# A change to a kernel

A Trainium2 kernel in raw Bass. Each change is traced through the code before it is run; then its result is given, and at the end why.

## The inputs

From the reference program:

~~~python
kernel_name = 'mk_adaln_d1_jaxref_r8_8dd2cb'
~~~

The reference program's inputs, by name, type and shape:

~~~text
L0_attn_feature: float32 [32, 256, 128]
L0_attn_wq_w: float32 [128, 128]
L0_attn_wq_b: float32 [128]
L0_attn_w2_w: float32 [128]
L0_attn_w2_b: float32 [1]
L0_attn_ln_g: float32 [128]
L0_attn_ln_b: float32 [128]
L0_ffn_router_w: float32 [128, 8]
L0_ffn_router_b: float32 [8]
L0_ffn_W1: float32 [8, 128, 512]
L0_ffn_b1: float32 [8, 512]
L0_ffn_W2: float32 [8, 512, 128]
L0_ffn_b2: float32 [8, 128]
L0_c: float32 [32, 128]
L0_wmod: float32 [128, 768]
~~~

## The kernel

This version passes the check below. Parts that the changes do not touch are left out, as marked.

~~~python
from contextlib import ExitStack
import concourse.bass as bass
from concourse import mybir
F32 = mybir.dt.float32
I32 = mybir.dt.int32
U32 = mybir.dt.uint32
ALU = mybir.AluOpType
ACT = mybir.ActivationFunctionType
AX = mybir.AxisListType
B, T, D = 32, 256, 128
W = 64
TB = 16
NBLK = T // TB
NSLOT = W // TB
G, GB = 4, B // 4
E, F = 8, 512
FC = F // 128
TOK = B * TB
NTOK = B * T
NROWT = NBLK * G
NSCAN = NBLK - NSLOT
LN_EPS = 1e-5
NFIRST = B // 4
MASKED = -1e37
TAKEN = -3e38
Q32 = 32
BY_QUADRANT = [g * GB + b8 for b8 in range(GB) for g in range(G)]
BY_QUADRANT_KEYS = [(g * GB + b8, k) for b8 in range(GB) for k in range(2) for g in range(G)]
CHUNKS = ((0, 6, 56), (6, 4, 42), (10, 3, 32), (13, 3, 32))
TILE0 = [sum(c[2] for c in CHUNKS[:n]) for n in range(len(CHUNKS))]
NTILES = sum(c[2] for c in CHUNKS)
MAXB = max(c[1] for c in CHUNKS)
MAXR = G * MAXB
MAXT = max(c[2] for c in CHUNKS)
RING = 8
LEAD = 5
WRING = 4
for _blk0, _nb, _nt in CHUNKS:
    assert _nt >= 2 * G * _nb + E - 1
SEGMENTS = ((0, 3, None, 0, None), (3, 7, 0, 14, None), (7, 10, 1, 14, 0), (10, 12, 2, 16, 1))
TAIL = ((3, 32, (10, 11, 12)),)
TICKS = 21
STEP0 = 2
NEXT_Q = STEP0 + 8
STREAMS = {}
def _streams():
# ... lines 47 to 49 left out
    for key, c, k, times in plan:
        STREAMS[key] = (c, k, times, tile, tuple(uses), tuple(w_uses))
# ... lines 52 to 59 left out
    for key, c, k, times in plan:
        WORD0[key] = word
        PACK.setdefault(c, (word, packed(k), k * times // packed(k)))
        word += k * times // packed(k)
    return word
def ring_uses(k, q, ring=RING):
    return (k - q + ring - 1) // ring
OUT, HIDDEN, RELU, OUTPUT, DONE = 1, 2, 3, 4, 5
def packed(k):
    return min(k // 2, 8)
CHUNK_USES = {}
WORD0, PACK = {}, {}
NWORDS = _streams()
def adaln_block_kernel(nc, feature, wq_w, wq_b, w2_w, w2_b, ln_g, ln_b, router_w, router_b,
                       W1, b1, W2, b2, c, wmod, out):
    h2_dram = nc.dram_tensor("h2_dram", [NTOK, D], F32, kind="Internal").ap()
    y_dram = nc.dram_tensor("y_dram", [1 + 2 * NTOK + 128 * NTILES + RING, D], F32, kind="Internal").ap()
    with ExitStack() as ctx:
        def sb(name, shape, dtype=F32):
            return ctx.enter_context(nc.sbuf_tensor(name, shape, dtype))
        def sem(name):
            return ctx.enter_context(nc.semaphore(name))
        ps_h = ctx.enter_context(nc.psum_tensor("ps_h", [128, 2, 512], F32))
        ps_y = ctx.enter_context(nc.psum_tensor("ps_y", [128, 512], F32))
        ps_x = ctx.enter_context(nc.psum_tensor("ps_x", [128, 512], F32))
        ps_wide = ctx.enter_context(nc.psum_tensor("ps_wide", [128, 1024], F32))
        ps_scan = ctx.enter_context(nc.psum_tensor("ps_scan", [128, 512], F32))
        ps_epi = ctx.enter_context(nc.psum_tensor("ps_epi", [128, 512], F32))
# ... lines 88 to 90 left out
        w2_sb = sb("w2_sb", [128, E, FC, D])
# ... lines 92 to 146 left out
        ones = sb("ones", [128, 128])
# ... lines 148 to 172 left out
        experts = sb("experts", [128, NWORDS], U32)
# ... lines 174 to 178 left out
        hid = sb("hid", [128, 2, FC, 128])
        y_out = sb("y_out", [128, RING, D])
# ... lines 181 to 184 left out
        b2_sb = sb("b2_sb", [128, E, D])
# ... lines 186 to 219 left out
        s_router = sem("s_router")
# ... lines 221 to 287 left out
        s_rank = sem("s_rank")
        s_hi = sem("s_hi")
        s_oh = sem("s_oh")
        s_tab = sem("s_tab")
        s_tabs = sem("s_tabs")
        s_xg = [sem(f"s_xg{q}") for q in range(RING)]
        s_xTp = sem("s_xTp")
        s_xT = sem("s_xT")
        s_w1c = [sem(f"s_w1c{q}") for q in range(WRING)]
        s_b2z = sem("s_b2z")
        s_h1 = sem("s_h1")
        s_hid = sem("s_hid")
        s_y = sem("s_y")
        s_yo = sem("s_yo")
        s_give = [sem(f"s_give{q}") for q in range(RING)]
        s_yc = [sem(f"s_yc{b}") for b in range(2)]
        s_cmb = sem("s_cmb")
        s_res = sem("s_res")
        s_out = [sem(f"s_out{b}") for b in range(2)]
        block = ctx.enter_context(nc.Block())
        def wait_apart(eng, semaphore, value):
            value = value if isinstance(value, int) else eng.snap(value)
            eng.wait_ge(s_const, 1)
            eng.wait_ge(semaphore, value)
        def load_rows(eng, n):
            eng.dma_start(rows_in[n % 4], feature[4 * n:4 * (n + 1)].rearrange("b (h p) d -> p (b h) d", p=128)
                          ).then_inc(s_x2[n % 4], 16)
        def norm_banks(n):
            return (ps_x, ps_y) if n % 2 == 0 else (ps_scan, ps_epi)
        @block.sync
        def _(sp):
# ... lines 319 to 324 left out
            sp.dma_start(wqb_col[:, :], wq_b.rearrange("(d a) -> d a", a=1)).then_inc(s_attn_w, 16)
            sp.dma_start(w2_col[:, :], w2_w.rearrange("(d a) -> d a", a=1)).then_inc(s_attn_w, 16)
            sp.dma_start(w2b_col[:, :], w2_b.rearrange("(d a) -> d a", a=1).to_broadcast([128, 1])
                         ).then_inc(s_attn_w, 16)
            sp.dma_start(lng_bc, ln_g.rearrange("(a d) -> a d", a=1).to_broadcast([128, D])).then_inc(s_attn_w, 16)
            sp.dma_start(lnb_bc, ln_b.rearrange("(a d) -> a d", a=1).to_broadcast([128, D])).then_inc(s_attn_w, 16)
            sp.dma_start(rw_sb[:, :], router_w).then_inc(s_router, 16)
            sp.dma_start(rb_sb[:, :], router_b.rearrange("(a e) -> a e", a=1).to_broadcast([128, E])
                         ).then_inc(s_router, 16)
            sp.wait_ge(s_b2z, 1)
            sp.dma_start(b2_sb[0:1, :, :], b2.rearrange("(a e) d -> a e d", a=1)).then_inc(s_router, 16)
            for b in range(B):
                g, b8 = b // GB, b % GB
                sp.dma_start(x_sb[TB * b8:TB * (b8 + 1), :, g, :],
                             feature[b].rearrange("(k t) d -> t k d", t=TB)).then_inc(s_x, 16)
            for n in range(4, NFIRST):
                sp.wait_ge(s_xt1, n - 3)
                load_rows(sp, n)
            for e in range(E):
                sp.dma_start(w2_sb[:, e, :, :], W2[e].rearrange("(c p) d -> p c d", p=128)).then_inc(s_w2, 16)
            def store_values(s):
                slot = s % NSLOT
                sp.wait_ge(s_v, 2 * s + 2)
                for g in range(G):
                    row = Q32 * g + TB * (slot % 2)
                    sp.dma_start(ring_rows[row:row + TB, slot // 2, :, :],
                                 v_rows[Q32 * g:Q32 * g + TB, :, :]).then_inc(s_ring, 16)
            def store_h2(blk):
                sp.wait_ge(s_h2r, blk + 1)
                sp.dma_start(h2_dram[TOK * blk:TOK * (blk + 1), :].rearrange("(g p) d -> p g d", p=128),
                             h2_row[:, :, :]).then_inc(s_h2st, 16)
            def load_results(blk):
                b = blk % 2
                for n, (blk0, _, _) in enumerate(CHUNKS):
                    if blk == blk0:
                        for q in range(RING):
                            sp.wait_ge(s_give[q], 16 * CHUNK_USES[n][q] + 16)
                if blk >= 2:
                    sp.wait_ge(s_out[b], 16 * G * (blk // 2))
                else:
                    sp.wait_ge(s_shift, 1)
                for k in range(2):
                    rows = 1 + k * NTOK + TOK * blk
                    sp.dma_start(yc[:, b, k, :, :],
                                 y_dram[rows:rows + TOK, :].rearrange("(g p) d -> p g d", p=128)
                                 ).then_inc(s_yc[b], 16)
            def store_result(blk):
                sp.wait_ge(s_res, blk + 1)
                for g in range(G):
                    sp.dma_start(out[GB * g:GB * (g + 1), TB * blk:TB * (blk + 1), :],
                                 yc[:, blk % 2, 0, g, :]).then_inc(s_out[blk % 2], 16)
            def rows_stored(blocks):
                sp.wait_ge(s_ring, 16 * G * blocks + ROWS0)
                sp.sem_inc(s_rows, 1)
            w_taken_by = [None] * WRING
            w_word = [None]
            def load_weights(key, n):
                chunk, k, _, tile0, _, _ = STREAMS[key]
                m = packed(k)
                if n % m == 0:
                    at = WORD0[key] + n // m
                    w_word[0] = sp.value_load(experts[0:1, at:at + 1], min_val=0, max_val=8 ** m - 1)
                q = n % k % WRING
                if w_taken_by[q] is not None:
                    sp.wait_ge(s_h1, w_taken_by[q] + 1 + SEED2)
                w_taken_by[q] = tile0 + n
                e = w_word[0] // 8 ** (n % m) % 8
                sp.dma_start(w1_cur[:, q, :], W1[bass.ds(e, 1), :, :].rearrange("a d f -> d (a f)")
                             ).then_inc(s_w1c[q], 16)
            def begin_weights(key):
                sp.wait_ge(s_tabs, STREAMS[key][0] + 1)
                for n in range(WLEAD):
                    load_weights(key, n)
# ... lines 398 to 400 left out
            for n_seg, (s0, s1, chunk, k, comb) in enumerate(SEGMENTS):
# ... lines 402 to 404 left out
                for s in range(s0, s1):
                    first = None if comb is None else CHUNKS[comb][0] + 2 * (s - s0)
                    if first is not None:
                        load_results(first)
                        load_results(first + 1)
                    for t in range(TICKS):
                        n = (s - s0) * k + t + WLEAD
                        if key and t < k and n < (s1 - s0) * k:
                            load_weights(key, n)
                        if first is not None and t == 10:
                            store_result(first)
                        if t == 15:
                            store_h2(s + NSLOT - 1)
                    if first is not None:
                        store_result(first + 1)
                    store_values(s)
                    rows_stored(s + 1)
            store_h2(NBLK - 1)
            for n_tail in range(len(TAIL)):
                key = ("tail", n_tail)
                begin_weights(key)
                for n in range(WLEAD, STREAMS[key][1]):
                    load_weights(key, n)
            rest = range(TAIL[0][2][0], NBLK)
            for blk in rest[:2]:
                load_results(blk)
            for blk in rest:
                store_result(blk)
                if blk + 2 in rest:
                    load_results(blk + 2)
            sp.wait_ge(s_ring, 16 * G * NSCAN + ROWS0)
            sp.wait_ge(s_h2st, 16 * NBLK + SEED)
            for b in range(2):
                sp.wait_ge(s_out[b], 16 * G * (NBLK // 2))
            for q in range(RING):
                sp.wait_ge(s_give[q], 16 * CHUNK_USES[len(CHUNKS) - 1][q] + 16)
        @block.gpsimd
        def _(pool):
            n = [0]
            def order(ins):
                ins.then_inc(s_pool, 1)
                n[0] += 1
                pool.wait_ge(s_pool, n[0])
            order(pool.memset(ident[:, :], 0.0))
            order(pool.affine_select(out=ident[:, :], in_=ident[:, :], compare_op=ALU.not_equal, fill=1.0,
                                     base=0, pattern=[[-1, 128]], channel_multiplier=1))
            pool.sem_inc(s_ident, 1)
            pool.memset(b2_sb[:, :, :], 0.0).then_inc(s_b2z, 1)
            order(pool.memset(mask[:, :, :], 0.0))
            order(pool.memset(below[:, :], 1.0))
            order(pool.memset(diag[:, :], 0.0))
            order(pool.memset(unit[:, :], 0.0))
            order(pool.memset(q_blk[:, :, :], 0.0))
            order(pool.memset(r_pad[:, 0:TB, :], 0.0))
            order(pool.memset(r_pad[:, TB, :], 1.0))
            order(pool.memset(coef_bd[:, :, :, :], 0.0))
            order(pool.memset(own_g[:, :], 0.0))
# ... lines 462 to 511 left out
            for q in range(RING):
                row = 1 + 2 * NTOK + 128 * NTILES + q
                pool.dma_start(y_dram[row:row + 1, :], y_out[0:1, q, :]).then_inc(s_give[q], 16)
            def rstd_of(n_th):
                pool.wait_ge(s_mvv, n_th * G)
                pool.tensor_tensor(rstd[:, :], mv[:, :, 1], eps_t[:, 0:G], ALU.add).then_inc(s_var, 1)
                pool.tensor_tensor(nmean[:, :], mv[:, :, 0], minus1[:, :], ALU.mult).then_inc(s_var, 1)
                pool.wait_ge(s_var, 3 * n_th - 1)
                pool.tensor_tensor(rstd[:, :], rstd[:, :], mhalf[:, 0:G], ALU.pow).then_inc(s_var, 1)
                pool.wait_ge(s_var, 3 * n_th)
                pool.tensor_tensor(nmr[:, :], nmean[:, :], rstd[:, :], ALU.mult).then_inc(s_rs, 1)
            taken_by = [None] * RING
            def gather(key, n):
                chunk, k, _, tile0, _, _ = STREAMS[key]
                blk0, nb, _ = CHUNKS[chunk]
                q = n % k % RING
                if taken_by[q] is not None:
                    pool.wait_ge(s_xTp, taken_by[q] + 1)
                taken_by[q] = tile0 + n
                pool.indirect_dma_start(xg[:, q, :], None, h2_dram[0:TOK * (blk0 + nb), :],
                                        bass.IndirectOffsetOnAxis(take_row[:, tile0 + n:tile0 + n + 1], 0)
                                        ).then_inc(s_xg[q], 16)
            def scatter(key, n):
                _, k, _, tile0, _, _ = STREAMS[key]
                q = n % k % RING
                pool.wait_ge(s_yo, tile0 + n + 1 + SEED2)
                pool.indirect_dma_start(y_dram, bass.IndirectOffsetOnAxis(give_row[:, tile0 + n:tile0 + n + 1], 0),
                                        y_out[:, q, :], None).then_inc(s_give[q], 16)
            def begin(key):
                pool.wait_ge(s_tabs, STREAMS[key][0] + 1)
                blk0, nb, _ = CHUNKS[STREAMS[key][0]]
                pool.wait_ge(s_h2st, 16 * (blk0 + nb) + SEED)
                for n in range(LEAD):
                    gather(key, n)
            def body(blk, key, it):
                k, times = STREAMS[key][1:3] if key else (0, 0)
                for t in range(TICKS if blk is not None else k + DONE + 1):
                    if blk is not None and t == 1:
                        rstd_of(2 * blk + 1)
                    if blk is not None and t == EPI_NORM - 1:
                        rstd_of(2 * blk + 2)
                    if t < k and it * k + t + LEAD < k * times:
                        gather(key, it * k + t + LEAD)
                    if 0 <= t - DONE < k:
                        scatter(key, it * k + t - DONE)
# ... lines 557 to 569 left out
        def _(act):
# ... lines 571 to 588 left out
            def tanh_values(blk, slot, done):
                wait_apart(act, s_yT, blk + SEED)
                wait_apart(act, s_vT, done)
                act.activation(gate_T[:, :].rearrange("p (b t) -> p b t", t=TB),
                               ring_T[:, :, bass.ds(slot * TB, TB)], ACT.Tanh).then_inc(s_tanh, 1)
            def scale_attn(blk, groups):
                if 0 in groups:
                    act.wait_ge(s_rs, 2 * blk + 1)
                for g in groups:
                    act.activation(z_sb[:, g, :], ps_epi[:, D * g:D * (g + 1)], ACT.Identity,
                                   scale=rstd[:, g:g + 1], bias=nmr[:, g:g + 1]).then_inc(s_z, 1)
            def normalise(blk, g):
                if g == 0:
                    wait_apart(act, s_rs, 2 * blk + 2)
                act.activation(z_sb[:, g, :], x_sb[:, blk, g, :], ACT.Identity,
                               scale=rstd[:, g:g + 1], bias=nmr[:, g:g + 1]).then_inc(s_xn, 1)
            def h2_cols(blk):
                act.wait_ge(s_h2ps, blk + 1)
                act.activation(h2_T[:, :], ps_epi[:, :], ACT.Copy).then_inc(s_h2, 1)
            def top_exp(blk):
                act.wait_ge(s_rt, blk * N_RT + RT_DTOP)
                act.activation(etop, dtop, ACT.Exp).then_inc(s_etop, 1)
            def queries_out(s):
                act.wait_ge(s_q_ps, s + 1)
                act.activation(q_blk[:, :, 0:TB], ps_scan[:, :].rearrange("p (b t) -> p b t", t=TB), ACT.Identity,
                               scale=w2_col[:, 0:1], bias=wqb_w2[:, 0:1]).then_inc(s_q, 1)
            def window_exp(s):
                act.wait_ge(s_cen, s + 1)
                act.activation(prob[:, :, :], score[:, :, :], ACT.Exp).then_inc(s_p, 1)
            def zero_exp(s):
                act.activation(z_zero, m_old, ACT.Exp, scale=-1.0, bias=w2b_col[:, 0:1]).then_inc(s_ez, 1)
            def old_rows(s):
                act.wait_ge(s_o_ps, s + 1 + SEED)
                act.activation(o_rows[:, :, :], ps_wide[:, :].rearrange("p (b d) -> p b d", d=D),
                               ACT.Copy).then_inc(s_o, 1)
            def values_out(s, half):
                act.wait_ge(s_v_ps, 2 * s + 1 + half)
                if half == 0:
                    act.wait_ge(s_ring, 16 * G * s + ROWS0)
                act.activation(v_rows[:, 4 * half:4 * half + 4, :],
                               ps_wide[:, 512 * half:512 * (half + 1)].rearrange("p (b d) -> p b d", d=D),
                               ACT.Copy).then_inc(s_v, 1)
            def step_exp(s, j):
                act.wait_ge(s_max, s * TB + j + 1)
                act.activation(wgt[:, j, 0:j + 1], cross[:, 0:j + 1, j], ACT.Exp,
                               bias=neg_max[:, j:j + 1]).then_inc(s_e, 1)
            def tile_cols(n, i):
                act.wait_ge(s_xTp, n + i + 1)
                act.wait_ge(s_h1, n + i + 1)
                act.activation(x_T[:, i % 2, :], ps_x[:, 0:128], ACT.Copy).then_inc(s_xT, 1)
            def relu(n, i, e):
                act.wait_ge(s_h1, n + i + 1 + SEED2)
                act.wait_ge(s_y, n + i + 1)
                for f in range(FC):
                    m = act.activation(hid[:, i % 2, f, :], ps_h[:, i % 2, 128 * f:128 * (f + 1)], ACT.Relu,
                                       bias=b1_sb[:, e, f:f + 1])
                m.then_inc(s_hid, 1)
            def tile_out(n, i, used):
                act.wait_ge(s_y, n + i + 1 + SEED2)
                act.wait_ge(s_give[i % RING], 16 * used + 16)
                act.activation(y_out[:, i % RING, :], ps_y[:, 0:128], ACT.Copy).then_inc(s_yo, 1)
            def body(s, blk, done, scan, key, it, n):
                k = STREAMS[key][1] if key else 0
                m = packed(k)
                words = [act.value_load(experts[0:1, bass.ds(it * (k // m) + WORD0[key] + w, 1)], min_val=0,
                                        max_val=8 ** m - 1) for w in range(k // m)] if k else []
                for t in range(TICKS if blk is not None else k + DONE + 1):
                    if scan:
                        if STEP0 <= t < STEP0 + TB:
                            step_exp(s, t - STEP0)
                    i = t - DONE
                    if 0 <= i < k:
                        tile_out(n, i, STREAMS[key][4][i % RING] + it * ring_uses(k, i % RING) + i // RING)
                    if scan:
                        if t == STEP0 + 2:
                            old_rows(s)
                        if t == NEXT_Q:
                            queries_out(s + 1)
                    if blk is not None:
                        if t == STEP0 + TB:
                            top_exp(blk)
                            if done is not None:
                                tanh_values(blk + 1, (blk + 1) % NSLOT, done)
                        if t in (STEP0, STEP0 + 1):
                            scale_attn(blk, range(2 * (t - STEP0), 2 * (t - STEP0) + 2))
                        if EPI_NORM <= t < EPI_NORM + G:
                            normalise(blk, t - EPI_NORM)
                        if t == EPI_LOGITS:
                            h2_cols(blk)
                    if scan and t == STEP0 + TB:
                        window_exp(s + 1)
                        zero_exp(s + 1)
                        for half in range(2):
                            values_out(s, half)
                    if 0 <= t - OUT < k:
                        tile_cols(n, t - OUT)
                    i = t - RELU
                    if 0 <= i < k:
                        relu(n, i, words[i // m] // 8 ** (i % m) % 8)
# ... lines 688 to 701 left out
            for n in range(len(TAIL)):
                key = ("tail", n)
                act.wait_ge(s_tabs, STREAMS[key][0] + 1)
                body(None, None, None, False, key, 0, STREAMS[key][3])
        @block.tensor
        def _(pe):
# ... lines 708 to 723 left out
            def transpose_groups(dst, src, sem_done):
                for g in range(G):
                    m = pe.transpose(dst[:, 128 * g:128 * (g + 1)], src[:, 128 * g:128 * (g + 1)], ident[:, :])
                m.then_inc(sem_done, 1)
# ... lines 728 to 737 left out
            for half in range(2):
                if half:
                    pe.wait_ge(s_ring, 1)
                else:
                    pe.wait_ge(s_vT, SEED2)
                    pe.wait_ge(s_pro, PRO_GATES)
                for b in range(B):
# ... lines 745 to 748 left out
            def y_to_rows(blk):
                pe.wait_ge(s_yT, blk + 1 + SEED)
                transpose_groups(ps_epi, y_T, s_ytok)
            def h2_to_cols(blk):
                pe.wait_ge(s_h2r, blk + 1)
                for g in range(G):
                    m = pe.transpose(ps_epi[:, 128 * g:128 * (g + 1)], h2_row[:, g, :], ident[:, :])
                m.then_inc(s_h2ps, 1)
            def logits(blk):
                pe.wait_ge(s_h2, blk + 1)
                for g in range(G):
                    m = pe.matmul(ps_epi[:, E * g:E * (g + 1)], h2_T[:, 128 * g:128 * (g + 1)], rw_sb[:, :],
                                  start=True, stop=True)
                m.then_inc(s_lg, 1)
            def queries(s):
                pe.wait_ge(s_r, s * N_R + SEED)
                pe.matmul(ps_scan[:, :], wq_sb[:, :], h_T[:, (s + NSLOT) % NBLK, :], start=True,
                          stop=True).then_inc(s_q_ps, 1)
            def scores(s):
                pe.wait_ge(s_q, s + 1)
                wait_apart(pe, s_vT, 2 * s + SEED2)
                for b in BY_QUADRANT:
                    g, b8 = b // GB, b % GB
                    m = pe.matmul(ps_scan[Q32 * g:Q32 * (g + 1), W * b8:W * (b8 + 1)], q_blk[:, b, :],
                                  ring_T[:, b, :], start=True, stop=True)
                m.then_inc(s_s_ps, 1)
            def cross_scores(s):
                wait_apart(pe, s_pT, s + 1)
                for b, k in BY_QUADRANT_KEYS:
                        g, b8 = b // GB, b % GB
                        quad = slice(Q32 * g, Q32 * (g + 1))
                        m = pe.matmul(ps_scan[quad, TB * b8:TB * (b8 + 1)], s_T[quad, b8, k, :],
                                      prob_T[quad, b8, k, 0:TB], start=(k == 0), stop=(k == 1))
                m.then_inc(s_r_ps, 1)
            def weigh_old(s):
                wait_apart(pe, s_rows, s + 1)
                for b, k in BY_QUADRANT_KEYS:
                        g, b8 = b // GB, b % GB
                        quad = slice(Q32 * g, Q32 * (g + 1))
                        m = pe.matmul(ps_wide[quad, D * b8:D * (b8 + 1)], prob_T[quad, b8, k, :],
                                      ring_rows[quad, k, b8, :], start=(k == 0), stop=(k == 1))
                m.then_inc(s_o_ps, 1)
            def values_cols(s):
                for half in range(2):
                    wait_apart(pe, s_coef, 2 * s + 1 + half)
                    if half == 0:
                        pe.wait_ge(s_o, s + 1)
                    for b8 in range(4 * half, 4 * half + 4):
                        at = 512 * half + G * TB * (b8 % 4)
                        m = pe.matmul(ps_wide[:, at:at + G * TB], o_rows[:, b8, :],
                                      coef_bd[:, b8, :, 0:TB], start=True, stop=True)
                    m.then_inc(s_vT_ps, 1)
            def values_rows(s, half):
                for b8 in range(4 * half, 4 * half + 4):
                    m = pe.matmul(ps_wide[:, D * b8:D * (b8 + 1)], coef_bd[:, b8, :, :], o_rows[:, b8, :],
                                  start=True, stop=True)
                m.then_inc(s_v_ps, 1)
            def route(n):
# ... lines 807 to 810 left out
                pe.matmul(ps_epi[:, 256:256 + E * nr], ones[:, :], pick[:, 0:nr, :], start=True,
                          stop=True).then_inc(s_rank, 1)
                for m in range(2 * t0, 2 * (t0 + nr)):
                    q, c, r = m // 4, m // 2 % 2, m % 2
# ... lines 815 to 817 left out
                pe.wait_ge(s_tabs, n + 1)
            def tile_transpose(n, i, used):
                pe.wait_ge(s_xg[i % RING], 16 * used + 16)
                pe.wait_ge(s_xT, n + i + 1)
                pe.transpose(ps_x[:, 0:128], xg[:, i % RING, :], ident[:, :]).then_inc(s_xTp, 1)
            def tile_hidden(n, i, used):
                pe.wait_ge(s_xT, n + i + 1 + SEED)
                pe.wait_ge(s_w1c[i % WRING], 16 * used + 16)
                pe.wait_ge(s_hid, n + i + 1)
                for f in range(FC):
                    m = pe.matmul(ps_h[:, i % 2, 128 * f:128 * (f + 1)], w1_cur[:, i % WRING, 128 * f:128 * (f + 1)],
                                  x_T[:, i % 2, :], start=True, stop=True)
                m.then_inc(s_h1, 1)
            def tile_output(n, i, e):
                pe.wait_ge(s_hid, n + i + 1 + SEED2)
                pe.wait_ge(s_yo, n + i + SEED2)
                for f in range(FC):
                    pe.matmul(ps_y[:, 0:128], hid[:, i % 2, f, :], w2_sb[:, e, f, :], start=(f == 0), stop=False)
                pe.matmul(ps_y[:, 0:128], ones[:, :], b2_sb[:, e, :], start=False, stop=True).then_inc(s_y, 1)
            pe.wait_ge(s_attn_w, 16 * 6)
            pe.wait_ge(s_router, 16 * 3)
            pe.wait_ge(s_w2, 16 * E)
            def body(s, blk, scan, key, it, n):
                k = STREAMS[key][1] if key else 0
                m = packed(k)
                words = [pe.value_load(experts[0:1, bass.ds(it * (k // m) + WORD0[key] + w, 1)], min_val=0,
                                       max_val=8 ** m - 1) for w in range(k // m)] if k else []
                for t in range(TICKS if blk is not None else k + DONE + 1):
                    if scan:
                        if t == 1:
                            cross_scores(s)
                            weigh_old(s)
                        if t == NEXT_Q:
                            queries(s + 1)
                        if t == STEP0 + TB:
                            values_cols(s)
                            scores(s + 1)
                            for half in range(2):
                                values_rows(s, half)
                    if blk is not None:
                        if t == 0:
                            if scan:
                                pe.wait_ge(s_cen, s + 1)
                            y_to_rows(blk)
                        if t == EPI_COLS:
                            h2_to_cols(blk)
                        if t == EPI_LOGITS:
                            logits(blk)
                    i = t - HIDDEN
                    if 0 <= i < k:
                        tile_hidden(n, i, STREAMS[key][5][i % WRING] + it * ring_uses(k, i % WRING, WRING)
                                    + i // WRING)
                    i = t - OUTPUT
                    if 0 <= i < k:
                        tile_output(n, i, words[i // m] // 8 ** (i % m) % 8)
                    if t < k:
                        tile_transpose(n, t, STREAMS[key][4][t % RING] + it * ring_uses(k, t % RING) + t // RING)
# ... lines 875 to 891 left out
        def _(dve):
            n = [0]
            def order(ins):
                ins.then_inc(s_pro, 1)
                n[0] += 1
                dve.wait_ge(s_pro, n[0])
# ... lines 898 to 923 left out
            def first_stats(k):
                dve.wait_ge(s_x2[k % 4], 16 * (k // 4 + 1))
                for i in range(8):
                    m = dve.bn_stats(st_all[:, 8 * k + i, :], rows_in[k % 4][:, i, :])
                m.then_inc(s_st1, 1)
                dve.wait_ge(s_st1, k + 1)
                for i in range(8):
                    m = dve.bn_aggr(mv_all[:, 8 * k + i, :], st_all[:, 8 * k + i, :])
                m.then_inc(s_mv1, 1)
            def first_scale(k):
                dve.wait_ge(s_rstd1, 2 * k + 2)
                for i in range(8):
                    n_th = 8 * k + i
                    m = dve.tensor_scalar(rows_in[k % 4][:, i, :], rows_in[k % 4][:, i, :], mv_all[:, n_th, 0:1],
                                          rstd_all[:, n_th:n_th + 1], ALU.subtract, ALU.mult)
                m.then_inc(s_xn1, 1)
            first_stats(0)
            first_stats(1)
            def clip(dst, src):
                order(dve.tensor_copy(ga_sb, src))
                order(dve.scalar_tensor_tensor(ga_abs, ga_sb, -1.0, ga_sb, ALU.mult, ALU.max))
                order(dve.tensor_scalar(ga_abs, ga_abs, 0.25, None, ALU.max))
                order(dve.tensor_scalar(ga_sgn, ga_sb, 0.0, 2.0, ALU.is_ge, ALU.mult))
                order(dve.scalar_tensor_tensor(dst, ga_sgn, -1.0, ga_abs, ALU.add, ALU.mult))
# ... lines 948 to 975 left out
            def gate_h(blk):
                dve.wait_ge(s_tanh, blk + 1)
                dve.scalar_tensor_tensor(y_T[:, :], gate_T[:, :], 1.0, h_T[:, blk, :], ALU.add,
                                         ALU.mult).then_inc(s_yT, 1)
            def norm_stats(src, n_th):
                for g in range(G):
                    m = dve.bn_stats(stats[:, g, :], src(g))
                m.then_inc(s_st, 1)
                dve.wait_ge(s_st, n_th)
                dve.tensor_copy(idle[:, :], stats[:, G - 1, 0:1])
                for g in range(G):
                    dve.bn_aggr(mv[:, g, :], stats[:, g, :]).then_inc(s_mvv, 1)
            def stats_attn(blk):
                dve.wait_ge(s_ytok, blk + 1)
                norm_stats(lambda g: ps_epi[:, D * g:D * (g + 1)], blk + 1)
            def epilogue(p, blk):
                if p % 2:
                    return
                g = (p - P_SCALE) % 8 // 2
                if P_SCALE <= p < P_SCALE + 8:
                    dve.wait_ge(s_z, G * blk + g + 1)
                    dve.tensor_tensor(z_sb[:, g, :], z_sb[:, g, :], g_scale[:, g, :], ALU.mult).then_inc(s_zg, 1)
                g = p % 8 // 2
                if P_RES <= p < P_RES + 8:
                    dve.wait_ge(s_zg, G * blk + g + 1)
                    dve.tensor_tensor(x_sb[:, blk, g, :], z_sb[:, g, :], x_sb[:, blk, g, :], ALU.add).then_inc(s_x1, 1)
                if P_STATS <= p < P_STATS + 8:
                    wait_apart(dve, s_x1, G * blk + g + 1)
                    dve.bn_stats(stats[:, g, :], x_sb[:, blk, g, :]).then_inc(s_st2, 1)
                if P_AGGR <= p < P_AGGR + 8:
                    if g == 0:
                        dve.wait_ge(s_st2, G * blk + G)
                        dve.tensor_copy(idle[:, :], stats[:, G - 1, 0:1])
                    dve.bn_aggr(mv[:, g, :], stats[:, g, :]).then_inc(s_mvv, 1)
                g = (p - P_MOD) % 8 // 2
                if P_MOD <= p < P_MOD + 8:
                    dve.wait_ge(s_xn, G * blk + g + 1)
                    dve.tensor_tensor(z_sb[:, g, :], z_sb[:, g, :], cb_row[:, g, :], ALU.mult).then_inc(s_h2a, 1)
                if P_SHIFT <= p < P_SHIFT + 8:
                    if g == 0:
                        dve.wait_ge(s_h2st, 16 * blk + SEED)
                    dve.wait_ge(s_h2a, G * blk + g + 1)
                    m = dve.tensor_tensor(h2_row[:, g, :], z_sb[:, g, :], sb_row[:, g, :], ALU.add)
                    if g == G - 1:
                        m.then_inc(s_h2r, 1)
            def over_e(v):
                return v.unsqueeze(2).to_broadcast([128, G, E])
            def over_g(v):
                return v.unsqueeze(1).to_broadcast([128, G, E])
            def route_a(blk):
                k = [0]
                def step(ins):
                    ins.then_inc(s_rt, 1)
                    k[0] += 1
                    dve.wait_ge(s_rt, blk * N_RT + k[0])
# ... lines 1031 to 1046 left out
            def route_b(blk):
                k = [RT_DTOP]
                def step(ins, last=False):
                    ins.then_inc(s_rt, 1)
                    k[0] += 1
                    if not last:
                        dve.wait_ge(s_rt, blk * N_RT + k[0])
# ... lines 1054 to 1060 left out
            def route(n):
# ... lines 1062 to 1066 left out
                def step(ins):
                    ins.then_inc(s_route, 1)
                    n_route[0] += 1
                    dve.wait_ge(s_route, n_route[0])
# ... lines 1071 to 1117 left out
                in_words = exp_f[:, 0:nt].rearrange("p (w i) -> p w i", i=m)
                step(dve.tensor_tensor(in_words, in_words, pow8[:, 0:m].unsqueeze(1).to_broadcast([128, words, m]),
                                       ALU.mult))
                step(dve.tensor_reduce(word_f[:, 0:words], in_words, AX.X, ALU.add))
                step(dve.tensor_copy(experts[:, word0:word0 + words], word_f[:, 0:words]))
                dve.wait_ge(s_tab, 2 * (t0 + nr))
                number, less, second, empty, away = (tab[:, k, 0:nt] for k in range(5))
                step(dve.tensor_copy(number, ps_epi[:, 0:nt]))
                step(dve.tensor_scalar(less, number, -1.0, 0.0, ALU.add, ALU.max))
                step(dve.tensor_scalar(second, number, float(NTOK), -float(NTOK), ALU.is_gt, ALU.mult))
                step(dve.tensor_tensor(take_row[:, tiles], less, second, ALU.add))
                step(dve.tensor_scalar(empty, number, 0.0, 128.0 * TILE0[n], ALU.is_equal, ALU.mult))
                step(dve.tensor_tensor(less, number, empty, ALU.add))
                step(dve.tensor_scalar(second, number, 0.0, None, ALU.is_equal))
                step(dve.tensor_tensor(away, second, spare[:, 0:nt], ALU.mult))
                dve.tensor_tensor(give_row[:, tiles], away, less, ALU.add).then_inc(s_tabs, 1)
                dve.wait_ge(s_tabs, n + 1)
            def combine(i, blk, b, half):
                g = i % G
                y1, y2 = yc[:, b, 0, g, :], yc[:, b, 1, g, :]
                if i == 0:
                    dve.wait_ge(s_yc[b], 32 * half + 32)
                if i >= G:
                    dve.wait_ge(s_cmb, 15 * blk + i - G + 1)
                if i < G:
                    dve.tensor_scalar(y1, y1, g1_all[:, bass.ds(blk * G + g, 1)], None, ALU.mult).then_inc(s_cmb, 1)
                elif i < 2 * G:
                    dve.scalar_tensor_tensor(y1, y2, g2_all[:, bass.ds(blk * G + g, 1)], y1, ALU.mult,
                                             ALU.add).then_inc(s_cmb, 1)
                elif i < 3 * G:
                    dve.tensor_tensor(y1, y1, g_ffn[:, g, :], ALU.mult).then_inc(s_cmb, 1)
                else:
                    m = dve.tensor_tensor(y1, y1, x_sb[:, blk, g, :], ALU.add)
                    m.then_inc(s_cmb if i < 4 * G - 1 else s_res, 1)
            def window_max(s):
                dve.wait_ge(s_s_ps, s + 1)
# ... lines 1154 to 1166 left out
            def window_sum(s):
                dve.wait_ge(s_p, s + SEED + 1)
                dve.wait_ge(s_o_ps, s + SEED)
                dve.transpose(prob_T[:, :, :, :].rearrange("p b k i -> p (b k) i"),
                              prob[:, :, :].rearrange("p b (k c) -> p (b k) c", c=Q32)).then_inc(s_pT, 1)
                dve.tensor_scalar(m_rel, m_old, w2b_col[:, 0:1], None, ALU.subtract).then_inc(s_sm, 1)
                dve.wait_ge(s_sm, s * N_SM + 4)
                dve.tensor_tensor(tmp_d[:, :, :], diag[:, :].unsqueeze(2).to_broadcast([128, TB, GB]),
                                  m_rel.unsqueeze(1).to_broadcast([128, TB, GB]), ALU.mult).then_inc(s_sm, 1)
                dve.tensor_reduce(z_part, prob[:, :, :], AX.X, ALU.add).then_inc(s_sm, 1)
                dve.wait_ge(s_sm, s * N_SM + 6)
                dve.wait_ge(s_ez, s + 1)
                dve.tensor_tensor(r_pad[:, TB, 0:GB], z_part, z_zero, ALU.add).then_inc(s_sm, 1)
            def build_system(s):
                dve.wait_ge(s_r_ps, s + 1)
                r_v = ps_scan[:, 0:GB * TB].rearrange("p (b j) -> p j b", j=TB)
                dve.tensor_tensor(tmp_r[:, :, :], r_v, below[:, :].unsqueeze(2).to_broadcast([128, TB, GB]),
                                  ALU.mult).then_inc(s_r, 1)
                dve.wait_ge(s_r, s * N_R + SEED + 1)
                dve.wait_ge(s_sm, (s + 1) * N_SM)
                dve.tensor_tensor(r_pad[:, 0:TB, 0:GB], tmp_r[:, :, :], tmp_d[:, :, :], ALU.add).then_inc(s_r, 1)
                dve.wait_ge(s_r, s * N_R + SEED + 2)
                dve.transpose(cross[:, :, :], r_pad[:, :, :]).then_inc(s_r, 1)
                dve.wait_ge(s_r, s * N_R + SEED + 3)
                dve.tensor_copy(cross[:, 0:TB, TB], cross[:, TB, 0:TB]).then_inc(s_cross, 1)
            def step_max(s, j):
                if j == 0:
                    dve.wait_ge(s_cross, s + 1)
                else:
                    dve.wait_ge(s_col, s * TB + j)
                dve.tensor_reduce(neg_max[:, j:j + 1], cross[:, 0:j + 1, j], AX.X, ALU.max,
                                  negate=True).then_inc(s_max, 1)
            def step_mix(s, j, place):
                dve.wait_ge(s_e, s * TB + j + 1)
                if j:
                    dve.wait_ge(s_row, s * TB + j)
                dve.scalar_tensor_tensor(prod[:, TB, 0:j + 1], wgt[:, j, 0:j + 1], 1.0, cross[:, 0:j + 1, TB],
                                         ALU.mult, ALU.mult, accum_out=col[:, TB:TB + 1]).then_inc(s_zsum, 1)
                dve.tensor_tensor(prod[:, 0:TB, 0:j + 1], cross[:, 0:j + 1, 0:TB].rearrange("p l i -> p i l"),
                                  wgt[:, j, 0:j + 1].unsqueeze(1).to_broadcast([128, TB, j + 1]),
                                  ALU.mult).then_inc(s_prod, 1)
                dve.wait_ge(s_zsum, s * TB + j + 1)
                dve.reciprocal(z_inv, col[:, TB:TB + 1]).then_inc(s_sum, 1)
                place(4 * j + 1)
                dve.wait_ge(s_prod, s * TB + j + 1)
                dve.tensor_reduce(col[:, 0:TB], prod[:, 0:TB, 0:j + 1], AX.X, ALU.add).then_inc(s_sum, 1)
                place(4 * j + 2)
                dve.wait_ge(s_sum, 2 * (s * TB + j + 1))
                dve.tensor_scalar(cross[:, j, 0:TB + 1], col[:, :], z_inv, None, ALU.mult).then_inc(s_col, 1)
                place(4 * j + 3)
            def step_row(s, j):
                dve.scalar_tensor_tensor(cross[:, 0:j + 1, j], wgt[:, j, 0:j + 1], z_inv,
                                         unit[:, TB - 1 - j:TB], ALU.mult, ALU.mult).then_inc(s_row, 1)
            def coefficients(s):
                dve.wait_ge(s_row, s * TB + TB)
                dve.transpose(coef[:, :, :], cross[:, 0:TB, :]).then_inc(s_coef_T, 1)
                dve.wait_ge(s_coef_T, s + 1)
                for half in range(2):
                    some = slice(4 * half, 4 * half + 4)
                    dve.tensor_tensor(coef_bd[:, some, :, 0:TB].rearrange("p b g l -> p g b l"),
                                      coef[:, :, some].rearrange("p l b -> p b l").unsqueeze(1).to_broadcast(
                                          [128, G, 4, TB]),
                                      own_g[:, :].unsqueeze(2).unsqueeze(3).to_broadcast([128, G, 4, TB]),
                                      ALU.mult).then_inc(s_coef, 1)
            def values_cols(s, half):
                wait_apart(dve, s_vT_ps, 2 * s + 1 + half)
                some = slice(4 * half, 4 * half + 4)
                dve.tensor_copy(ring_T[:, :, bass.ds((s % NSLOT) * TB, TB)].rearrange(
                                    "p (g b) t -> p g b t", g=G)[:, :, some, :],
                                ps_wide[:, 512 * half:512 * half + 4 * G * TB].rearrange(
                                    "p (b g t) -> p g b t", g=G, t=TB)
                                ).then_inc(s_vT, 1)
            dve.wait_ge(s_router, 16 * 3)
            dve.wait_ge(s_const, 1)
            dve.wait_ge(s_shift, 1)
            def body(s, blk, scan, key, it, n, comb, more=True):
                k = STREAMS[key][1] if key else 0
                def place(p):
                    if blk is not None and p < 4 * TB:
                        epilogue(p, blk)
                    if p % 2 and p // 32 < len(comb):
                        combine(p % 32 // 2, *comb[p // 32])
                for t in range(TICKS if blk is not None else k + DONE):
                    j = t - STEP0
                    if scan and t == 1:
                        window_sum(s)
                    if blk is not None and t == 1:
                        stats_attn(blk)
                    if scan and t == 1:
                        build_system(s)
                    if scan and 0 <= j < TB:
                        step_max(s, j)
                        if j:
                            step_row(s, j - 1)
                        place(4 * j)
                        step_mix(s, j, place)
                    elif j >= 0 and not scan:
                        for p in range(4):
                            place(4 * j + p)
                    if scan and j == TB:
                        dve.wait_ge(s_col, s * TB + TB)
                        step_row(s, TB - 1)
                        coefficients(s)
                    if blk is not None and j == TB:
                        route_a(blk)
                    if scan and j == TB:
                        values_cols(s, 0)
                        values_cols(s, 1)
                    if blk is not None and j == TB:
                        route_b(blk)
                        if more:
                            gate_h(blk + 1)
                    if scan and j == TB:
                        window_max(s + 1)
            gate_h(0)
# ... lines 1282 to 1304 left out
SEED = 1
SEED2 = 2
WLEAD = 3
ROWS0 = 2
PRO_SILU, PRO_CT, PRO_GATES = 3, 4, 19
RT_DTOP, N_RT = 13, 16
N_SM, N_R = 7, 3
EPI_NORM = STEP0 + 8
EPI_COLS = STEP0 + 14
EPI_LOGITS = STEP0 + 15
P_SCALE, P_RES, P_STATS, P_AGGR, P_MOD, P_SHIFT = 4, 8, 16, 24, 40, 48
_INS = ['L0_attn_feature', 'L0_attn_wq_w', 'L0_attn_wq_b', 'L0_attn_w2_w', 'L0_attn_w2_b', 'L0_attn_ln_g',
        'L0_attn_ln_b', 'L0_ffn_router_w', 'L0_ffn_router_b', 'L0_ffn_W1', 'L0_ffn_b1', 'L0_ffn_W2',
        'L0_ffn_b2', 'L0_c', 'L0_wmod']
_OUTS = [((32, 256, 128), 'float32')]
def kernel(**inputs):
# ... lines 1321 to 1326 left out
    for name in _INS:
        a = _np.ascontiguousarray(inputs[name])
        arrays[f"in_{name}_dram"] = a
        args.append(nc.dram_tensor(f"in_{name}_dram", a.shape, _mybir.dt.from_np(a.dtype), kind="ExternalInput").ap())
    for i, (shape, dtype) in enumerate(_OUTS):
        dt = _mybir.dt.from_np(_np.dtype(dtype))
        args.append(nc.dram_tensor(f"out_{i}_dram", shape, dt, kind="ExternalOutput").ap())
# ... lines 1334 to 1338 left out
~~~

## The check

Each version is built for the chip and then run in the instruction-level simulator with its race detector on. The run must end, and the outputs must be finite and agree with the reference within bounds. A version can fail by a data race, a semaphore race, a deadlock, NaN or inf, wrong values, a read of memory that it has not written, or a refusal by the build. The simulator fills memory that was never written with NaN and refuses most reads of bytes that still belong to an earlier tile.

## Change 1, to the kernel above

~~~diff
--- before.py
+++ after.py
@@ -294,7 +294,6 @@
         s_xTp = sem("s_xTp")
         s_xT = sem("s_xT")
         s_w1c = [sem(f"s_w1c{q}") for q in range(WRING)]
-        s_b2z = sem("s_b2z")
         s_h1 = sem("s_h1")
         s_hid = sem("s_hid")
         s_y = sem("s_y")
@@ -331,8 +330,8 @@
             sp.dma_start(rw_sb[:, :], router_w).then_inc(s_router, 16)
             sp.dma_start(rb_sb[:, :], router_b.rearrange("(a e) -> a e", a=1).to_broadcast([128, E])
                          ).then_inc(s_router, 16)
-            sp.wait_ge(s_b2z, 1)
-            sp.dma_start(b2_sb[0:1, :, :], b2.rearrange("(a e) d -> a e d", a=1)).then_inc(s_router, 16)
+            sp.dma_start(b2_sb[:, :, :], b2.rearrange("(a e) d -> a e d", a=1).to_broadcast([128, E, D])
+                         ).then_inc(s_router, 16)
             for b in range(B):
                 g, b8 = b // GB, b % GB
                 sp.dma_start(x_sb[TB * b8:TB * (b8 + 1), :, g, :],
@@ -449,7 +448,6 @@
             order(pool.affine_select(out=ident[:, :], in_=ident[:, :], compare_op=ALU.not_equal, fill=1.0,
                                      base=0, pattern=[[-1, 128]], channel_multiplier=1))
             pool.sem_inc(s_ident, 1)
-            pool.memset(b2_sb[:, :, :], 0.0).then_inc(s_b2z, 1)
             order(pool.memset(mask[:, :, :], 0.0))
             order(pool.memset(below[:, :], 1.0))
             order(pool.memset(diag[:, :], 0.0))
@@ -643,10 +641,6 @@
                     m = act.activation(hid[:, i % 2, f, :], ps_h[:, i % 2, 128 * f:128 * (f + 1)], ACT.Relu,
                                        bias=b1_sb[:, e, f:f + 1])
                 m.then_inc(s_hid, 1)
-            def tile_out(n, i, used):
-                act.wait_ge(s_y, n + i + 1 + SEED2)
-                act.wait_ge(s_give[i % RING], 16 * used + 16)
-                act.activation(y_out[:, i % RING, :], ps_y[:, 0:128], ACT.Copy).then_inc(s_yo, 1)
             def body(s, blk, done, scan, key, it, n):
                 k = STREAMS[key][1] if key else 0
                 m = packed(k)
@@ -656,9 +650,6 @@
                     if scan:
                         if STEP0 <= t < STEP0 + TB:
                             step_exp(s, t - STEP0)
-                    i = t - DONE
-                    if 0 <= i < k:
-                        tile_out(n, i, STREAMS[key][4][i % RING] + it * ring_uses(k, i % RING) + i // RING)
                     if scan:
                         if t == STEP0 + 2:
                             old_rows(s)
@@ -830,10 +821,11 @@
                 m.then_inc(s_h1, 1)
             def tile_output(n, i, e):
                 pe.wait_ge(s_hid, n + i + 1 + SEED2)
-                pe.wait_ge(s_yo, n + i + SEED2)
+                pe.wait_ge(s_yo, n + i + 1)
                 for f in range(FC):
-                    pe.matmul(ps_y[:, 0:128], hid[:, i % 2, f, :], w2_sb[:, e, f, :], start=(f == 0), stop=False)
-                pe.matmul(ps_y[:, 0:128], ones[:, :], b2_sb[:, e, :], start=False, stop=True).then_inc(s_y, 1)
+                    m = pe.matmul(ps_y[:, 256 * (i % 2):256 * (i % 2) + 128], hid[:, i % 2, f, :], w2_sb[:, e, f, :],
+                                  start=(f == 0), stop=(f == FC - 1))
+                m.then_inc(s_y, 1)
             pe.wait_ge(s_attn_w, 16 * 6)
             pe.wait_ge(s_router, 16 * 3)
             pe.wait_ge(s_w2, 16 * E)
@@ -1132,6 +1124,11 @@
                 step(dve.tensor_tensor(away, second, spare[:, 0:nt], ALU.mult))
                 dve.tensor_tensor(give_row[:, tiles], away, less, ALU.add).then_inc(s_tabs, 1)
                 dve.wait_ge(s_tabs, n + 1)
+            def tile_out(n, i, used, e):
+                dve.wait_ge(s_y, n + i + 1 + SEED2)
+                dve.wait_ge(s_give[i % RING], 16 * used + 16)
+                dve.tensor_tensor(y_out[:, i % RING, :], ps_y[:, 256 * (i % 2):256 * (i % 2) + 128], b2_sb[:, e, :],
+                                  ALU.add).then_inc(s_yo, 1)
             def combine(i, blk, b, half):
                 g = i % G
                 y1, y2 = yc[:, b, 0, g, :], yc[:, b, 1, g, :]
@@ -1241,12 +1238,18 @@
             dve.wait_ge(s_shift, 1)
             def body(s, blk, scan, key, it, n, comb, more=True):
                 k = STREAMS[key][1] if key else 0
+                m = packed(k)
+                words = [dve.value_load(experts[0:1, bass.ds(it * (k // m) + WORD0[key] + w, 1)], min_val=0,
+                                        max_val=8 ** m - 1) for w in range(k // m)] if k else []
                 def place(p):
                     if blk is not None and p < 4 * TB:
                         epilogue(p, blk)
                     if p % 2 and p // 32 < len(comb):
                         combine(p % 32 // 2, *comb[p // 32])
-                for t in range(TICKS if blk is not None else k + DONE):
+                def result(i):
+                    tile_out(n, i, STREAMS[key][4][i % RING] + it * ring_uses(k, i % RING) + i // RING,
+                             words[i // m] // 8 ** (i % m) % 8)
+                for t in range(TICKS if blk is not None else k + DONE + 1):
                     j = t - STEP0
                     if scan and t == 1:
                         window_sum(s)
@@ -1259,10 +1262,14 @@
                         if j:
                             step_row(s, j - 1)
                         place(4 * j)
+                        if 0 <= t - DONE < k:
+                            result(t - DONE)
                         step_mix(s, j, place)
                     elif j >= 0 and not scan:
                         for p in range(4):
                             place(4 * j + p)
+                    if not (scan and 0 <= j < TB) and 0 <= t - DONE < k:
+                        result(t - DONE)
                     if scan and j == TB:
                         dve.wait_ge(s_col, s * TB + TB)
                         step_row(s, TB - 1)
~~~

### Trace

1. Hunks in order.
 - `s_b2z` is removed, along with the SP wait on it and the Pool memset of `b2_sb`.
 - The b2 DMA now fills `b2_sb[:, :, :]` with a 128-partition broadcast and increments `s_router` by 16.
 - ACT loses `tile_out` (PSUM `ps_y[:, 0:128]` to `y_out`, increments `s_yo`) and its call.
 - PE `tile_output` waits `s_yo` at `n + i + 1` instead of `n + i + SEED2`, writes `ps_y` at column `256 * (i % 2)`, and drops the ones-by-b2 matmul.
 - DVE gains `tile_out` (adds `b2_sb[:, e, :]`), the `experts` word loads and `result`. Its loop runs to `k + DONE + 1`.

2. Who writes `b2_sb` before the first read? The new DMA writes all 128 partitions from a source that repeats, which the Trainium skill's DMA page allows for a source. `s_router` still receives three increments of 16 (router_w, router_b, b2). DVE runs `dve.wait_ge(s_router, 16 * 3)` before the definition of `body`, and 48 needs all three DMAs to land in full. The memset that the removed wait ordered is gone too, so no second writer remains. Closed.

3. Is the new DVE operand set legal? `tensor_tensor` takes one PSUM input (`ps_y`), one SBUF input (`b2_sb`) and writes SBUF `y_out`, all fp32, [128, 128], starting at partition 0. There is only one PSUM tensor input. The `experts` words are written by DVE in `route`, whose `step` waits on each increment and which ends with `dve.wait_ge(s_tabs, n + 1)`. With `key` None, k = 0 and the comprehension is skipped, so `8 ** m` is not evaluated. Legal and written.

4. Does the bias still enter the sum exactly once? The old form summed `ones` against `b2_sb`, nonzero only in partition 0, which gives b2[e] on every row. The new form adds b2[e] per row. The last of the FC = 4 matmuls has `stop=(f == FC - 1)` and carries the `s_y` increment. The arithmetic agrees.

5. `s_yo` counts. `scatter` waits `tile0 + n + 1 + SEED2`, so tile x's output brings the count to x + 3, two of which are seeds; the seeding lines are left out. The old PE wait for global tile x was x + 2, meaning tiles 0 to x - 1 had been evacuated. The new wait is x + 1, meaning tiles 0 to x - 2.
 - x = 0 waits 1 and x = 1 waits 2, both met by the seeds.
 - x = 2 waits 3, met by the evacuation of tile 0.
 - x = 7 waits 8, met by tile 5.
 For the same columns, tile x reuses those of x - 2 and is ordered. At byte level the double buffer holds. Each stream's k is 14, 16 or 32, all even, so parity does not repeat across iterations.

6. Are the two halves in different banks? `ps_y` is [128, 512] fp32, 2048 bytes per partition, which is one bank. Columns 0–127 are bytes 0–511 and columns 256–383 are bytes 1024–1535. Both halves lie in the same bank, on all four quadrants. The whole PSUM is already shared out: `ps_h` 2, `ps_y` 1, `ps_x` 1, `ps_wide` 2, `ps_scan` 1, `ps_epi` 1, which makes eight.

7. Can PE write tile 1 while DVE reads tile 0? The waits before PE's tile 1 are `s_hid >= 1 + 1 + 2 = 4` (relu of tile 1 on ACT) and `s_yo >= 2` (seeds only). The relu of tile 1 waits `s_h1 >= 4` and `s_y >= 2`, and the latter is below tile 0's own count of 3. `s_h1` for tile 1 comes from PE, which waits `s_xT`, `s_w1c` and `s_hid`. None of these is incremented after DVE's `tile_out(0)`. DVE's read of tile 0 waits only `s_y >= 3` and `s_give`. After tile 0's matmul the DVE read and PE's next four matmuls are therefore unordered.

8. Does another route order them by ticks? DVE calls `result(0)` at t = 5, after `step_max` and `place` of j = 3. PE calls `tile_output(1)` at t = 5. At that tick PE has no wait on `s_col`, `s_row` or `s_sum`, and its `cross_scores` wait on `s_pT` belongs to t = 1, before the read. A middle pair (tiles 7 and 6, t = 11) is the same: the t = 10 `queries` wait is on `s_r`, from `build_system` at t = 1. The Trainium skill's PSUM page says that a TensorE write and a VectorE read in one bank and quadrant at once raise a collision even at disjoint columns, and are not arbitrated. This suspicion stays open as a fault. `start=True` on the neighbour also clears the bank's bits, but tile 0's group is already closed and only bits are cleared, so that part is harmless.

9. Does moving `tile_out` to DVE close a cycle during the segments? `result(i)` at DVE tick i + 5 needs PE tick i + 4, ACT tick i + 3 and PE tick i + 2. ACT's `step_exp` at t needs DVE's `step_max` of the same t, which precedes `result`. For k = 16 the last is `result(15)` at t = 20, inside TICKS = 21, and t = 18's `result(13)` precedes `coefficients` and needs PE t = 17. In `store_result(first)` at SP t = 10, the DVE combine ends at j = 7, t = 9. No cycle there.

10. The tail is different. SP loads all 32 tail weights before `load_results(10)`. `TAIL` names blocks 10, 11 and 12, apparently the DVE's `comb` there; the calling lines are left out. If so, `combine` at p = 1 (t = 2) waits `s_yc`, which SP feeds only after the weights. DVE would not reach `result(0)` at t = 5. PE would stop at local tile 2 (`s_yo >= n + 3`), after hidden tile 4, and SP would stop at weight 9, which needs hidden tile 5. That would be a hang, late in the run and resting on an unseen call.

11. The remaining places close. `y_out[:, q, :]` reuse waits `s_give[i % RING]` at `16 * used + 16`, as on ACT before. The relu reuse of `hid[:, i % 2]` still waits `s_y` at x + 1, which means tile x - 2's matmuls are done. In the tail the extra tick gives `result(31)` at t = 36, the last of 38 ticks.

12. Weighing: the unordered PE write and DVE read of the one `ps_y` bank follows from printed lines and the seeds of step 5, and arises from the first pair of tiles, on every schedule, as a missing ordering. The tail hang comes much later and needs an unprinted call. The forecast is a PSUM bank conflict on `ps_y` between `tile_output` of tile x and `tile_out` of tile x - 1, with the tail hang as second candidate.

Verdict before the run: it fails with a data race (chance of passing: 6 in 100).

### Result

The version failed with a data race.

~~~text
PsumBankConflict: PSUM bank conflict (core 0): PE WRITE(ps_y) and the earlier DVE READ(ps_y) both use PSUM bank 2, partitions 0-31, and nothing orders them: the earlier instruction is DVE instruction #1048 and engine PE is only synchronized with DVE instructions through #1034.
Prior Instruction I-14367 : DVE TensorTensor out=[dt.float32@y_out_set:[[1024, 128], [1, 128]]] in=[dt.float32@ps_y_set:[[512, 128], [1, 128]], dt.float32@b2_sb_set:R[DVE_tmp_14374][[1024, 128], [1, 128]]] op=AluOpType.add  update:S[s_yo]++1
Current Instruction I-8644 :  PE Matmult out=[dt.float32@ps_y_set+256:[[512, 128], [1, 128]]] in=[dt.float32@w2_sb_set:R[PE_tmp_8642][[4096, 128], [1, 128]], dt.float32@hid_set+512:[[1024, 128], [1, 128]]] start_tensor_calc=True stop_tensor_calc=False tile_size=(128, 128) tile_position=(0, 0) 
~~~

## Trying a fix

Steps 6 and 7 found it: the PE matmul into `ps_y_set+256` has only waited through DVE #1034, not read #1048 of bank 2, because of `n + i + 1`. All eight banks are taken, so the evacuation must be awaited. Step 10's likely tail hang is the second fault: the combines must follow the results.

~~~diff
--- before.py
+++ after.py
@@ -822,5 +822,5 @@
             def tile_output(n, i, e):
                 pe.wait_ge(s_hid, n + i + 1 + SEED2)
-                pe.wait_ge(s_yo, n + i + 1)
+                pe.wait_ge(s_yo, n + i + SEED2)
                 for f in range(FC):
                     m = pe.matmul(ps_y[:, 256 * (i % 2):256 * (i % 2) + 128], hid[:, i % 2, f, :], w2_sb[:, e, f, :],
@@ -1266,5 +1266,5 @@
                             result(t - DONE)
                         step_mix(s, j, place)
-                    elif j >= 0 and not scan:
+                    elif j >= 0 and not scan and blk is not None:
                         for p in range(4):
                             place(4 * j + p)
@@ -1286,4 +1286,7 @@
                     if scan and j == TB:
                         window_max(s + 1)
+                if blk is None:
+                    for p in range(32 * len(comb)):
+                        place(p)
             gate_h(0)
             window_max(0)
~~~

Tile x now waits for x + 2 on `s_yo`, the two seeds and tiles 0 to x - 1, so no PE write meets a DVE read in bank 2. In segments, result x - 1 needs only PE's preceding tick, so no cycle appears. In the tail, DVE finishes all 32 results before any `s_yc` wait, while SP loads its weights freely. The risk left is the unprinted DVE call and loop code. Chance of passing: 85 in 100.

The patched version passed the check.

The run confirms that the restored wait orders DVE's reads before PE's writes in `ps_y`; the patched version was not run on a chip. It cures the fault and gives up the one-tile lead, so the alternating columns remain without use. The tail edits guess at left-out calls, untested alone. "must follow the results" is too strong: earlier `load_results`, with stores interleaved, could serve. "needs only PE's preceding tick" omits `s_give`.

## Why change 1 failed

The deciding rule, from the message and the Trainium skill's PSUM page, is that two engines on one bank and quadrant must be ordered, whichever columns they touch. Before the change, `pe.wait_ge(s_yo, n + i + SEED2)` ordered ACT's read of `ps_y` before PE's next tile. On a chip an actual overlap would raise `PSUM_COLLISION` and the reader would mostly get wrong data, by the same page; not run.

The trace in hindsight. The forecast was right. Steps 6 to 8 decided it: one bank, and no path from DVE's read of tile 0 to PE's write of tile 1. The result settles that doubt.

Step 11 is false: "the extra tick gives `result(31)` at t = 36, the last of 38 ticks". Ticks run 0 to 37, so the last is t = 37, and t = 36 was already in the old range `k + DONE` = 37.

Step 10's tail hang rested on the left-out DVE calls, and no run showed it. The patched version does not have it, because DVE makes the tail's `combine` calls after all its results. Step 5 took the seeding from left-out lines.

To carry over. When a change double-buffers a PSUM tile and loosens the writer's wait by one, check that the halves do not share a 2 KiB bank in the same 32-partition quadrant; where they do, the reader must still be ordered before the next matmul, even at disjoint columns.
